# A change to a kernel

A Trainium2 kernel in Tile. Each change is traced through the code before it is run; then its result is given, and at the end why.

## The inputs

From the reference program:

~~~python
kernel_name = 'mk_adj_preln_d4_adj_64_060e91'
~~~

The reference program's inputs, by name, type and shape:

~~~text
x: float32 [4096, 64]
adj: float32 [4096, 4096]
L0_gnn_W: float32 [64, 64]
L0_gnn_b: float32 [64]
L0_gnn_scale: float32 []
L0_gnn_Wq: float32 [64, 64]
L0_gnn_bq: float32 [64]
L0_gnn_scale_q: float32 []
L0_gnn_Wk: float32 [64, 64]
L0_gnn_bk: float32 [64]
L0_gnn_scale_k: float32 []
L0_gnn_att_bias: float32 []
L0_gnn_att_scale: float32 []
L1_gnn_weight: float32 [64, 64]
L1_gnn_bias: float32 [64]
L2_gnn_t: float32 [1]
L3_gnn_W: float32 [64, 128]
~~~

## The kernel

This version passes the check below. Parts that the changes do not touch are left out, as marked.

~~~python
import random
from collections import deque
from contextlib import ExitStack
from types import SimpleNamespace
import concourse.bass as bass
import concourse.tile as tile
from concourse import mybir
from concourse.masks import make_identity
from concourse._compat import with_exitstack
F32 = mybir.dt.float32
BF16 = mybir.dt.bfloat16
FP8 = mybir.dt.float8e4
FP16 = mybir.dt.float16
I16 = mybir.dt.int16
AF = mybir.ActivationFunctionType
ALU = mybir.AluOpType
AX = mybir.AxisListType
I32 = mybir.dt.int32
PSUM = bass.MemoryType.PSUM
N = 4096
D = 64
P = 128
NT = N // P
IB = 512
NIB = N // IB
CI = IB // P
CG = 2
NG = NT // CG
EPS = 1e-5
MAX_NEIGH = 100
UP, STEP = 2.0**23, 2.0**11
V_B, V_BQK, V_BIAS, V_SC = 0, D, 3 * D, 4 * D
NV = 4 * D + 5
W_L, W_QK, W_1, W_X = 0, D, 3 * D, 4 * D
NW = 5 * D
# ... lines 36 to 45 left out
):
    nc = tc.nc
    cpool = ctx.enter_context(tc.tile_pool(name="const", bufs=1))
    vec = cpool.tile([P, NV], F32, name="vec")
# ... lines 50 to 52 left out
    w_sb = cpool.tile([P, NW], F32, name="w_sb")
    wxn_sb = cpool.tile([P, 2, D], F32, name="wxn_sb")
    def weights_in():
        for s in range(2):
            nc.sync.dma_start(out=w_sb[s * D : (s + 1) * D, :], in_=wts)
    def more_in():
        for s in range(2):
            half = slice(s * D, (s + 1) * D)
            nc.sync.dma_start(out=wxn_sb[half, 0, :], in_=wts[:, W_X : W_X + D])
            nc.sync.dma_start(out=wxn_sb[half, 1, :], in_=wnb[0:D, 0:D])
    one = cpool.tile([P, 1], F32, name="one")
    nc.vector.memset(one, 1.0)
    eps = cpool.tile([P, 1], F32, name="eps")
    nc.vector.memset(eps, EPS)
    eps_up = cpool.tile([P, 1], F32, name="eps_up")
    nc.vector.memset(eps_up, EPS / UP / UP)
    ident = cpool.tile([P, P], F32, name="ident")
    make_identity(nc, ident)
    fold = cpool.tile([P, D], F32, name="fold")
    nc.vector.tensor_tensor(fold, ident[:, 0:D], ident[:, D:P], ALU.add)
    unstep = cpool.tile([P, 3], F32, name="unstep")
    nc.vector.tensor_scalar(unstep, ident[:, 0 : 2 * 32 + 1 : 32], -1.0 / 128, None, ALU.mult)
    after = cpool.tile([P, P], BF16, name="after")
    rest = cpool.tile([P, P], BF16, name="rest")
    exp_s = cpool.tile([P, 3], F32, name="exp_s")
    nc.scalar.activation(exp_s, scal[:, 0:3], AF.Exp)
    att_a = cpool.tile([P, 1], F32, name="att_a")
    att_c = cpool.tile([P, 1], F32, name="att_c")
# ... lines 81 to 83 left out
    UNIT = 2.0 ** (127 - MAX_NEIGH)
    level = cpool.tile([P, 2], F32, name="level")
    for n, unit in enumerate((UNIT, 1.0)):
        nc.vector.memset(level[0:D, n : n + 1], unit * STEP / UP)
        nc.vector.memset(level[D:P, n : n + 1], unit / UP)
    turn_v = cpool.tile([P, 1], F32, name="turn_v")
    odd = cpool.tile([P, NIB * NT], F32, name="odd")
    nc.gpsimd.memset(odd, 0.0)
    def bc(col, r):
        return col.unsqueeze(2).to_broadcast([P, r, D])
    def over_rows(v, r):
        return v.unsqueeze(1).to_broadcast([P, r, v.shape[-1]])
    def model(general):
        sfx = "_g" if general else ""
        stack = ExitStack()
        def pool(name, bufs, on=stack, **kw):
            return on.enter_context(tc.tile_pool(name=name + sfx, bufs=bufs, **kw))
        HR = 8
        ROWS = ((16, 16), (0, 16))
        main = pool("main", 1)
        x_sb = main.tile([P, NT, D], F32, name="x_sb" + sfx)
        fa = main.tile([P, NT, D], F32, name="fa" + sfx)
        rdegs = main.tile([P, NT], F32, name="rdegs" + sfx)
        def rows_in(gr):
            r0, n = ROWS[gr]
            for r in range(r0, r0 + n, HR):
                rows = slice(r, r + HR)
                nc.sync.dma_start(out=x_sb[:, rows, :], in_=x[:, rows, :])
        rows_in(0)
        order0 = tuple(reversed(range(NIB)))
        first_cols = [g for r0, n in ROWS for g in range(r0 // CG, (r0 + n) // CG)]
        todo = [
# ... lines 116 to 118 left out
        def get_mask(mp, ib):
            masks[ib] = mp.tile([P, NT, IB], FP8, name=f"mask{ib}{sfx}")
        loaded = [0]
        def load_masks(n):
            while n and not general and loaded[0] < len(todo) and todo[loaded[0]][0] in masks:
                ib, g = todo[loaded[0]]
                nc.gpsimd.dma_start(out=masks[ib][:, g * CG : (g + 1) * CG, :], in_=adjt[ib, g])
                loaded[0] += 1
                n -= 1
        EARLY = 4
        CHECKED = 3
        parts = pool("parts", 1)
        s2a = parts.tile([P, NT, 2, D], FP16, name="s2a" + sfx)
        epi = pool("epi", 1)
        ck = None if general else pool("ck", 1)
        pm = pool("pm", 1, space=PSUM)
        mp0 = pool("mask_a", 1, side="right")
        for ib in order0[:EARLY]:
# ... lines 137 to 139 left out
        fb = kpool.tile([P, NT, D], F32, name="fb" + sfx)
        kt = kpool.tile([P, NT // 2, P], F32, name="kt" + sfx)
        def rows_tile(name, tag, on=epi, bufs=1, dtype=F32):
            return on.tile([P, CI, D], dtype, tag=name, name=f"{name}{tag}{sfx}", bufs=bufs)
        def small(name, tag, on=epi, n=CI):
            return on.tile([P, n], F32, tag=name, name=f"{name}{tag}{sfx}")
        def evacuated(ib, acc, layer, scale=None, vector=False):
            asb = epi.tile([P, IB], F32, tag="asb", name=f"asb{layer}_{ib}{sfx}", bufs=3)
            if scale is None:
                nc.scalar.copy(asb, acc)
            elif vector:
                nc.vector.tensor_scalar(asb, acc, scale, None, ALU.mult)
            elif isinstance(scale, float):
                nc.scalar.activation(asb, acc, AF.Copy, scale=scale)
            else:
                nc.scalar.activation(asb, acc, AF.Identity, scale=scale)
            return asb
        def turned(asb, b, tag):
            if b is None:
                pt = pm.tile([P, CI, D], F32, tag="pr", name=f"pt{tag}{sfx}")
            else:
                pt = bank(b, f"pt{tag}", (P, CI, D))
            for c in range(CI):
                nc.tensor.matmul(
                    pt[:, c, :], asb[:, c * P : (c + 1) * P], fold, start=True, stop=True
                )
            return pt
        def split(h, s2, rows):
            nc.gpsimd.tensor_scalar(s2[:, rows, 0, :], h, 1.0 / STEP, None, ALU.mult)
            nc.vector.scalar_tensor_tensor(
                s2[:, rows, 1, :], s2[:, rows, 0, :], -STEP, h, ALU.mult, ALU.add
            )
        def rsqrt(v, tag, on=epi, n=CI, key=""):
            y, a = (small(f"rs_{a}{key}", tag, on, n) for a in "ya")
            nc.vector.tensor_scalar(
                y.bitcast(I32), v.bitcast(I32), -0.5, 1597463007.0, ALU.mult, ALU.add
            )
            for _ in range(3):
                nc.gpsimd.tensor_tensor(a, y, y, ALU.mult)
                nc.gpsimd.tensor_tensor(a, a, v, ALU.mult)
                nc.gpsimd.tensor_scalar(a, a, -0.5, 1.5, ALU.mult, ALU.add)
                nc.gpsimd.tensor_tensor(y, y, a, ALU.mult)
            return y
        def norm(rows, h, tag, table, up=UP):
            xr = x_sb[:, rows, :]
            st = small("st", tag)
# ... lines 186 to 188 left out
            xc = rows_tile("xc", tag)
            nc.gpsimd.tensor_tensor(xc, xr, bc(st, CI), ALU.add)
            yield
            sq = rows_tile("sq", tag)
            nc.scalar.activation(sq, xc, AF.Square)
            yield
            va = small("va", tag)
            nc.vector.tensor_reduce(va, sq, AX.X, ALU.add)
            if table:
                yield
# ... lines 199 to 204 left out
            else:
# ... lines 206 to 208 left out
                yield
            nc.vector.scalar_tensor_tensor(h, xc, 0.0, bc(rs, CI), ALU.max, ALU.mult)
            yield
        jobs = deque()
        def push(job, lag):
            jobs.append([job, lag])
        def step():
            for job in list(jobs):
                if job[0] is not None and next(job[0], jobs) is jobs:
                    job[0] = None
                job[1] -= 1
                if job[1] > 0:
                    break
            while jobs and jobs[0][0] is None and jobs[0][1] <= 0:
                jobs.popleft()
        ready = {}
        def need(layer, t):
            while t // CI not in ready.setdefault(layer, set()):
                assert jobs
                step()
        def drain():
            while jobs:
                step()
        def block(ib):
            return slice(ib * CI, (ib + 1) * CI)
        def load(stream, ib, g, name):
            at = stream.tile([P, CG, IB], F32, tag="at", name=f"{name}_{ib}_{g}{sfx}")
            nc.sync.dma_start(out=at, in_=adjt[ib, g])
            return at
        checks = deque(() if general else range(NIB * NT))
        more = []
        def check(tiles=1):
            if not checks:
                return
            k = checks.popleft()
            ib, t = divmod(k, NT)
            if tiles == 2 and k % 2 == 0:
                checks.popleft()
                at = more[0].tile([P, CG, IB], F32, tag="ckw", name=f"ckw_{k}", bufs=more[1])
                nc.sync.dma_start(out=at, in_=adjt[ib, t // CG])
            else:
                at = ck.tile([P, IB], F32, tag="ck", name=f"ck_{k}", bufs=CHECKED)
                nc.sync.dma_start(out=at, in_=adjt[ib, t // CG][:, t % CG, :])
            nc.vector.scalar_tensor_tensor(
                at, at, 0.0, at, ALU.not_equal, ALU.not_equal, accum_out=odd[:, k : k + 1]
            )
# ... lines 255 to 266 left out
        brow = pro.tile([P, 3 * D], BF16, name="brow" + sfx)
        ones = pro.tile([P, P], BF16, name="ones" + sfx)
        nc.vector.memset(ones, 1.0)
        def bias_rows():
            v = vec[:, V_B : V_B + 3 * D]
            sel = pro.tile([P, 3], F32, name="sel" + sfx)
            high = pro.tile([P, 3 * D], BF16, name="high" + sfx)
            left, part = (
                pro.tile([P, 3 * D], F32, name=f"brow_{a}{sfx}") for a in ("left", "part")
            )
            total = pro.tile([P, 3 * D], F32, name="brow_sum" + sfx)
# ... lines 278 to 287 left out
        class Listing:
            HOP, TRIALS = 0.15, 2500
            def __init__(self):
                self.parts = []
            def add(self, engine, us, emit, *after, takes=(), frees=None, at=0.0):
                part = SimpleNamespace(
                    engine=engine, us=us, emit=emit, after=after, takes=takes, frees=frees, at=at,
                    n=len(self.parts), then=[], place=None,
                )
                for q in after:
                    q.then.append(part)
                self.parts.append(part)
                return part
# ... lines 301 to 349 left out
        def newton(v, tag, m):
            y, a = (small(f"n{b}{tag}", "", pro, m) for b in "ya")
            nc.vector.tensor_scalar(
                y.bitcast(I32), v.bitcast(I32), -0.5, 1597463007.0, ALU.mult, ALU.add
            )
            for _ in range(3):
                nc.vector.tensor_tensor(a, y, y, ALU.mult)
                nc.vector.scalar_tensor_tensor(a, a, -0.5, v, ALU.mult, ALU.mult)
                nc.vector.scalar_tensor_tensor(y, a, 1.5, y, ALU.add, ALU.mult)
            return y
        TURN = ("pm", "pa")
        def turn_tile(part, name, shape=(P, CI, P)):
            on, tag = (pm, "pr") if part.place == "pm" else (pa0, "pa")
            return on.tile(list(shape), F32, tag=tag, name=name + sfx)
        def before0(todo, gr, bias):
            v = SimpleNamespace()
            r0, R = ROWS[gr]
            HALF = range(R // HR)
            K, HK = R // 2, HR // 2
            lead = gr == 0
            def add(engine, us, emit, *after, **kw):
                return todo.add(engine, us, emit, *after, **kw)
            def rows(u):
                return slice(r0 + u * HR, r0 + (u + 1) * HR)
            def of(u, n=1):
                return slice(u * HR * n, (u + 1) * HR * n)
            def buffer(tag, name, shape):
                return pro.tile(shape, F32, tag=f"{tag}{gr}", name=f"{name}{gr}{sfx}")
            def numbers(name, n=1):
                return small(f"{name}{gr}", "", pro, R * n)
            def begin(_):
                v.st, v.va = numbers("st"), numbers("va")
                v.xc, v.sq = buffer("A", "xc", [P, R, D]), buffer("B", "sq", [P, R, D])
            def mean(u):
                def emit(_):
                    if u == 0:
                        begin(_)
                    nc.vector.tensor_reduce(v.st[:, of(u)], x_sb[:, rows(u), :], AX.X, ALU.add)
                return emit
            def scaled(_):
                nc.vector.tensor_scalar(v.st, v.st, -1.0 / D, None, ALU.mult)
            def centred(u):
                return lambda _: nc.vector.tensor_tensor(
                    v.xc[:, of(u), :], x_sb[:, rows(u), :], bc(v.st[:, of(u)], HR), ALU.add
                )
            def squared(to, frm, part):
                return lambda _: nc.scalar.activation(
                    getattr(v, to)[:, part, :], getattr(v, frm)[:, part, :], AF.Square
                )
            def variance(u):
                return lambda _: nc.vector.tensor_reduce(
                    v.va[:, of(u)], v.sq[:, of(u), :], AX.X, ALU.add
                )
            def roots(_):
                nc.vector.tensor_scalar(v.va, v.va, 1.0 / D, EPS, ALU.mult, ALU.add)
                v.rs = newton(v.va, f"x{gr}", R)
            def normed(u):
                return lambda _: nc.vector.scalar_tensor_tensor(
                    v.xc[:, of(u), :], v.xc[:, of(u), :], 0.0, bc(v.rs[:, of(u)], HR),
                    ALU.max, ALU.mult,
                )
# ... lines 411 to 415 left out
            xc = [add("DVE", 0.65, centred(u), last) for u in HALF]
            sq = [add("ACT", 0.62, squared("sq", "xc", of(u)), xc[u]) for u in HALF]
            va = [add("DVE", 0.64, variance(u), sq[u]) for u in HALF]
            rs = add("DVE", 2.4, roots, *va)
            xn = [add("DVE", 0.65, normed(u), rs) for u in HALF]
            def turned_half(frm, u, name):
                def emit(part):
                    frm_rows = frm(u)
                    pt = turn_tile(part, f"pt_{name}{gr}_{u}", (P, HR // 2, P))
                    for k in range(HR // 2):
                        nc.tensor.transpose(
                            pt[:, k, :],
                            frm_rows[:, 2 * k : 2 * k + 2, :].rearrange("p c d -> p (c d)"), ident,
                        )
                    setattr(v, f"pt{name}{u}", pt)
                return emit
            def laid(to, u, name):
                def emit(_):
                    if to is None:
                        into = kt[:, r0 // 2 : (r0 + R) // 2, :]
                    else:
                        if not hasattr(v, to):
                            setattr(v, to, buffer("B", to, [P, K, P]))
                        into = getattr(v, to)
                    nc.scalar.copy(into[:, u * HK : (u + 1) * HK, :], getattr(v, f"pt{name}{u}"))
                return emit
            def across(frm, name, needs, to, waits=()):
                done = []
                for u in HALF:
                    t = add("PE", 1.15, turned_half(frm, u, name), *needs[u], takes=TURN)
                    done.append(add("ACT", 0.6, laid(to, u, name), t, *waits, frees=t))
                return done
            ht = across(lambda u: v.xc[:, of(u), :], "h", [[x] for x in xn], "ht")
            def product(frm, pairs, n, first, start, name):
                w = n * D
                sets = K if n == 1 else HK
                def emit(_):
                    if start:
                        v.ps = ppro.tile([P, CG, IB], F32, tag="ps", name=f"ps_{name}{gr}{sfx}")
                        for s in range(2):
                            half = slice(s * D, (s + 1) * D)
                            nc.tensor.matmul(
                                v.ps[:, s, 0 : sets * w].rearrange("p (k d) -> p k d", d=w), ones[half, :],
                                brow[half, first : first + w].unsqueeze(1).to_broadcast([D, sets, w]),
                                start=True, stop=False, skip_group_check=True,
                            )
                    for k, pair in pairs:
                        for s in range(2):
                            half = slice(s * D, (s + 1) * D)
                            nc.tensor.matmul(
                                v.ps[:, s, k * w : (k + 1) * w], getattr(v, frm)[half, pair, :],
                                w_sb[half, first : first + w],
                                start=False, stop=True, skip_group_check=True,
                            )
                return emit
            hs = []
            for u in HALF:
                pairs = [(k, k) for k in range(u * HK, (u + 1) * HK)]
                hs.append(
                    add(
                        "PE", 1.4, product("ht", pairs, 1, W_L, u == 0, "h"), ht[u], *hs, bias,
                        **({"takes": ("ps",)} if u == 0 else {}),
                    )
                )
            def h_out(u):
                def emit(_):
                    if u == 0:
                        v.t = buffer("A", "t", [P, 2, K, D])
                    k = slice(u * HK, (u + 1) * HK)
                    nc.scalar.copy(
                        v.t[:, :, k, :], v.ps.rearrange("p s (k d) -> p s k d", d=D)[:, :, k, :]
                    )
                return emit
            th = [
                add("ACT", 0.6, h_out(u), hs[u], *ht, **({"frees": hs[0]} if u == HALF[-1] else {}))
                for u in HALF
            ]
            def times(name, frm, n):
                def emit(_):
                    sg = numbers(f"sg{name}", n)
                    nc.scalar.activation(sg, getattr(v, frm)[:, :, :, 0], AF.Sigmoid)
                    setattr(v, f"sg{name}", sg)
                return emit
            def squares(name, frm, buf, n, j):
                def emit(_):
                    if j == 0:
                        setattr(v, f"sq{name}", buffer(buf, f"sq{name}", [P, R * n, D]))
                    part = slice(j * HR, (j + 1) * HR)
                    nc.scalar.activation(
                        getattr(v, f"sq{name}")[:, part, :], getattr(v, frm + "f")[:, part, :],
                        AF.Square,
                    )
                return emit
            def time_sums(name, n, scales):
                def emit(_):
                    tm, t2 = numbers(f"tm{name}", n), numbers(f"t2{name}", n)
                    sg = getattr(v, f"sg{name}")
                    for j in range(n):
                        nc.vector.tensor_scalar(
                            tm[:, j::n], sg[:, j::n], exp_s[:, scales + j : scales + j + 1], 1.1,
                            ALU.mult, ALU.add,
                        )
                    nc.vector.tensor_tensor(t2, tm, tm, ALU.mult)
                    setattr(v, f"tm{name}", tm)
                    setattr(v, f"t2{name}", t2)
                return emit
            def norms(name, n, j):
                def emit(_):
                    if j == 0:
                        setattr(v, f"rr{name}", numbers(f"rr{name}", n))
                    part = slice(j * HR, (j + 1) * HR)
                    nc.vector.tensor_reduce(
                        getattr(v, f"rr{name}")[:, part], getattr(v, f"sq{name}")[:, part, 1:D],
                        AX.X, ALU.add,
                    )
                return emit
            def ratio(name, n):
                def emit(_):
                    rr, t2 = getattr(v, f"rr{name}"), getattr(v, f"t2{name}")
                    nc.vector.tensor_scalar(rr, rr, 1e-8, None, ALU.max)
                    nc.vector.scalar_tensor_tensor(rr, t2, -1.0, rr, ALU.add, ALU.mult)
                    y = newton(rr, f"{name}{gr}", R * n)
                    nc.vector.scalar_tensor_tensor(rr, t2, -1.0, y, ALU.add, ALU.mult)
                return emit
            def factors(name, frm, buf, n, scales, frm_parts, waits):
                def flat(_):
                    setattr(v, frm + "f", flatten(getattr(v, frm)))
                    times(name, frm + "t", n)(_)
                def flatten(t):
                    if n == 1:
                        setattr(v, frm + "t", t)
                        return t.rearrange("p s k d -> p (s k) d")
                    setattr(v, frm + "t", t.rearrange("p u s k d -> p (u s) k d"))
                    return t.rearrange("p u s k d -> p (u s k) d")
                sg = add("ACT", 0.26, flat, *frm_parts)
                tm = add("DVE", 0.2 + 0.2 * n, time_sums(name, n, scales), sg)
                sq, rr = [], []
                for j in range(n * len(HALF)):
                    sq.append(
                        add("ACT", 0.57, squares(name, frm, buf, n, j), sg, *waits, *sq[-1:])
                    )
                    rr.append(add("DVE", 0.62, norms(name, n, j), sq[-1], *rr[-1:]))
                return add("DVE", 2.8, ratio(name, n), tm, *rr)
            rh = factors("h", "t", "B", 1, 0, th, hs)
            def by_half(a):
                return a.rearrange("p (k s) d -> p s k d", s=2)
            def h_rows(u):
                def emit(_):
                    k = slice(u * HK, (u + 1) * HK)
                    rr = v.rrh.rearrange("p (s k) -> p s k", s=2)[:, :, k]
                    nc.vector.tensor_tensor(
                        by_half(fb[:, rows(u), :]), v.t[:, :, k, :],
                        rr.unsqueeze(3).to_broadcast([P, 2, HK, D]), ALU.mult,
                    )
                return emit
            def h_times(u):
                def emit(_):
                    k = slice(u * HK, (u + 1) * HK)
                    nc.scalar.copy(
                        fb[:, rows(u), 0].rearrange("p (k s) -> p s k", s=2),
                        v.tmh.rearrange("p (s k) -> p s k", s=2)[:, :, k],
                    )
                return emit
# ... lines 579 to 582 left out
            def q_out(u):
                def emit(_):
                    if u == 0:
                        v.tq = buffer("C", "tq", [P, len(HALF), 2, 2 * HK, D])
                    nc.scalar.copy(v.tq[:, u].rearrange("p s k d -> p s (k d)"), v.ps)
                return emit
# ... lines 589 to 598 left out
            def qk_rows(u, j, engine):
                def emit(_):
                    if j == 1 and u == 0:
                        v.kr = buffer("A", "kr", [P, R, D])
                    part = slice(u * 2 * HR, (u + 1) * 2 * HR)
                    r3 = v.rrq[:, part].rearrange("p (s k j) -> p s k j", s=2, j=2)[:, :, :, j]
                    to = v.kr[:, of(u), :] if j else fa[:, rows(u), :]
                    engine.tensor_tensor(
                        by_half(to),
                        v.tq[:, u].rearrange("p s (k j) d -> p s k j d", j=2)[:, :, :, j, :],
                        r3.unsqueeze(3).to_broadcast([P, 2, HK, D]), ALU.mult,
                    )
                return emit
            def qk_times(u, j):
                def emit(_):
                    part = slice(u * 2 * HR, (u + 1) * 2 * HR)
                    to = v.kr[:, of(u), :] if j else fa[:, rows(u), :]
                    nc.scalar.mul(
                        to[:, :, 0].rearrange("p (k s) -> p s k", s=2),
                        v.tmq[:, part].rearrange("p (s k j) -> p s k j", s=2, j=2)[:, :, :, j],
                        (-1.0, 1.0)[j],
                    )
                return emit
            kr, krw, fq = [], [], {}
            for u in HALF:
                kr.append(add("DVE", 0.65, qk_rows(u, 1, nc.vector), rq, *kr))
                krw.append(add("ACT", 0.23, qk_times(u, 1), kr[u]))
            for u in reversed(HALF):
                if lead:
                    q = add("DVE", 0.65, qk_rows(u, 0, nc.vector), rq)
                else:
                    q = add("POOL", 1.35, qk_rows(u, 0, nc.gpsimd), rq)
                fq[u] = add("ACT", 0.23, qk_times(u, 0), q)
            ktd = across(lambda u: v.kr[:, of(u), :], "k", [[x] for x in krw], None)
            return hw, fq, ktd
        def count_constants():
            tmp = epi.tile([P, 2, P], F32, tag="sup", name="tri")
            tri, diag = tmp[:, 0, :], tmp[:, 1, :]
            nc.gpsimd.memset(tri, 1.0)
            nc.gpsimd.affine_select(
                out=tri,
                in_=tri,
# ... lines 641 to 646 left out
            yield
            nc.vector.tensor_scalar(diag, ident, float(MAX_NEIGH * 128), None, ALU.mult)
            nc.vector.scalar_tensor_tensor(after, tri, -128.0, diag, ALU.mult, ALU.add)
            nc.vector.tensor_scalar(rest, after, -1.0, -128.0, ALU.mult, ALU.add)
            yield
            wn = wxn_sb[:, 1, :]
            size = epi.tile([P, D], F32, tag="sq", name="wn_size")
            nc.vector.scalar_tensor_tensor(size, wn, -1.0, wn, ALU.mult, ALU.max)
            lanes = epi.tile([P, P], F32, tag="res", name="wn_lanes")
            nc.gpsimd.memset(lanes, 1.0)
            yield
            pw = pm.tile([P, D], F32, tag="pr", name="pw")
            nc.tensor.matmul(pw, lanes[0:D, :], size[0:D, :], start=True, stop=True)
            yield
            bound, steps, turn = (small(f"wn_{a}", "", epi, 1) for a in ("b", "s", "t"))
            nc.vector.tensor_reduce(bound, pw, AX.X, ALU.max)
            nc.vector.tensor_scalar(bound, bound, 8.0, 2.0**-100, ALU.mult, ALU.max)
            EXP = 2.0**23
            nc.vector.tensor_scalar(
                steps.bitcast(I32), bound.bitcast(I32), 1.0 / EXP, 0.0, ALU.mult, ALU.add
            )
            nc.vector.tensor_scalar(
                turn.bitcast(I32), steps.bitcast(I32), -EXP, 278.0 * EXP, ALU.mult, ALU.add
            )
            nc.vector.tensor_scalar(
                turn_v.bitcast(I32), steps.bitcast(I32), EXP, -EXP, ALU.mult, ALU.add
            )
            nc.vector.tensor_scalar(wn, wn, turn, None, ALU.mult)
        stream0 = pool("stream0", 1, l0) if general else None
        spare, turn = [], [0]
        qts = {}
        def queries_turned(ib, pt):
            for c in range(CI):
                for s in range(2):
                    nc.tensor.matmul(
                        pt[s * D : (s + 1) * D, c, :], fa[:, ib * CI + c, :], ident,
                        start=True, stop=True, skip_group_check=True,
                    )
        def queries_laid(ib, pt):
            qt = work.tile([P, IB], F32, tag="qt", name=f"qt_{ib}{sfx}", bufs=2)
            nc.scalar.copy(qt, pt.rearrange("p c i -> p (c i)"))
            qts[ib] = qt
        def queries(ib):
            for _ in range(9):
                yield
            pt = pm.tile([P, CI, P], F32, tag="pr", name=f"pq_{ib}{sfx}")
            queries_turned(ib, pt)
            yield
            queries_laid(ib, pt)
        def rows0(ib, asb):
            tag = f"0_{ib}"
            rows = block(ib)
            yield
            yield
            pt = turned(asb, None, tag)
            yield
            sup = rows_tile("sup", tag)
            nc.scalar.copy(sup, pt)
            sq = rows_tile("sq", tag)
            nc.scalar.activation(sq, pt, AF.Square)
            yield
            inn = small("inn", tag)
            nc.vector.tensor_reduce(inn, sq, AX.X, ALU.add)
            nc.vector.scalar_tensor_tensor(inn, sq[:, :, 0], -2.0, inn, ALU.mult, ALU.add)
            nc.vector.scalar_tensor_tensor(inn, inn, -1.0, inn, ALU.mult, ALU.max)
            nc.vector.tensor_scalar(inn, inn, 1e-8, None, ALU.max)
            rs = rsqrt(inn, tag)
            nc.gpsimd.tensor_tensor(sup, sup, bc(rs, CI), ALU.mult)
            nc.gpsimd.tensor_tensor(x_sb[:, rows, :], x_sb[:, rows, :], sup, ALU.add)
            yield
            yield
            h = fa[:, rows, :]
            yield from norm(rows, h, tag, False)
            split(h, s2a, rows)
            ready.setdefault(1, set()).add(ib)
            nc.gpsimd.tensor_tensor(
                x_sb[:, rows, :], x_sb[:, rows, :], over_rows(bias1, CI), ALU.add
            )
        def scores(ib, g):
            turn[0] = (turn[0] + 1) % 3
            on = spare[0] if spare and turn[0] == 0 else pp
            ps = on.tile([P, CG, IB], F32, tag="pp", name=f"ps_{ib}_{g}{sfx}")
            for c in range(CG):
                half = slice(c * D, (c + 1) * D)
                nc.tensor.matmul(
                    ps[:, c, :], kt[half, g, :], qts[ib][half, :], start=True, stop=True
                )
            return ps
        def sigmoids(ps):
            nc.scalar.activation(ps, ps, AF.Sigmoid, bias=att_c, scale=att_a)
        def masked(ib, g, ps):
            att = work.tile(
                [P, CG, IB], F32, tag="att", name=f"att_{ib}_{g}{sfx}", bufs=2 if general else 3
            )
            mask = masks[ib][:, g * CG : (g + 1) * CG, :]
            if general:
                at = load(stream0, ib, g, "at0")
                nc.vector.tensor_tensor(att, ps, at, ALU.mult)
                nc.vector.tensor_scalar(mask, at, 0.0, None, ALU.not_equal, saturate=False)
            else:
                nc.vector.tensor_tensor(att, ps, mask, ALU.mult)
            return att
        def gather(acc, lhs, g, rhs, at):
            for c in range(CG):
                t = g * CG + c
                nc.tensor.matmul(
                    acc[c * D : (c + 1) * D, :], lhs[:, t, :], rhs[:, c, :],
                    start=(at == 0), stop=(at == NG - 1), skip_group_check=True,
                )
        def first_rows_and_block():
            listing = Listing()
            add = listing.add
            bias = add("POOL", 3.8, lambda _: bias_rows(), at=6.5)
            for n in range(0 if general else len(todo) * EARLY // NIB * 5 // 8):
                add("POOL", 0.56, lambda _: load_masks(1), at=2.2 * max(n - 5, 0))
            made = [before0(listing, gr, bias) for gr in range(len(ROWS))]
            v = SimpleNamespace(att=[], pt={}, acc=None, at=0)
            asked = {}
            last = NIB - 1
            def turn_q(ib):
                def emit(part):
                    v.pt[ib] = turn_tile(part, f"pq_{ib}")
                    queries_turned(ib, v.pt[ib])
                return emit
            for ib in (last, last - 1):
                hw, fq, ktd = made[0]
                q = add(
                    "PE", 1.2, turn_q(ib), fq[max(fq)], *asked.values(), takes=TURN
                )
                asked[ib] = add(
                    "ACT", 0.6, lambda _, ib=ib: queries_laid(ib, v.pt[ib]), q, frees=q
                )
            def make_room(_):
                v.acc = pa0.tile([P, IB], F32, tag="pa", name=f"acc0_{last}{sfx}")
            room = add("PE", 0.0, make_room, asked[last], takes=("pa",))
            scored, spread = [], []
            for n, (ib, g) in enumerate(todo[: NG + 2]):
                gr = next(i for i, (r0, m) in enumerate(ROWS) if r0 <= g * CG < r0 + m)
                hw, fq, ktd = made[gr]
                u = (g * CG - ROWS[gr][0]) // HR
                tile = SimpleNamespace(ib=ib, g=g)
                begun = n >= NG
                def emit_scores(_, tile=tile):
                    tile.ps = scores(tile.ib, tile.g)
                def emit_masked(_, tile=tile):
                    tile.att = masked(tile.ib, tile.g, tile.ps)
                    v.att.append((tile.ib, tile.g, tile.att))
                def emit_gather(_, tile=tile):
                    gather(v.acc, fb, tile.g, tile.att, v.at)
                    v.at += 1
                sc = add(
                    "PE", 1.0, emit_scores, ktd[u], asked[ib], *(scored if begun else ()),
                    takes=("pp0", "pp1"),
                )
                sg = add("ACT", 1.2, lambda _, tile=tile: sigmoids(tile.ps), sc)
                mu = add(
                    "DVE", 1.25, emit_masked, sg, *(spread if begun else ()), frees=sc,
                    takes=("att0", "att1") if general else ("att0", "att1", "att2"),
                )
                if begun:
                    continue
                scored.append(sc)
                spread.append(mu)
                add("PE", 1.0, emit_gather, mu, hw[u], room, frees=mu)
            listing.run(("pm", "pa", "ps", "pp0", "pp1", "att0", "att1", "att2"))
            return v.acc, v.att[-2:]
        with tc.manual_schedule():
            acc, late = first_rows_and_block()
            push(rows0(order0[0], evacuated(order0[0], acc, 0)), 10)
            pro_stack.close()
            mp1 = pool("mask_b", 1, side="right")
            for ib in order0[EARLY:]:
                get_mask(mp1, ib)
            spare.append(pool("pp1", 1, l0, space=PSUM))
            if not general:
                push(count_constants(), 1)
            asking = iter(())
            def on():
                step()
                next(asking, None)
            for k in range(NG + 2, len(todo) + 2, 2):
                now = []
                for d in range(2):
# ... lines 830 to 834 left out
                    load_masks(1)
                    if d == 0 and not general:
                        on()
                if k % 8:
                    check()
                for n, (ib, g, att) in enumerate(late):
                    at = (k - 2 + n) % NG
                    if at == 0:
                        acc = pa0.tile([P, IB], F32, tag="pa", name=f"acc0_{ib}{sfx}")
                        if ib > 0:
                            asking = queries(ib - 1)
                    gather(acc, fb, g, att, at)
                    if at == NG - 1:
                        push(rows0(ib, evacuated(ib, acc, 0)), 10)
                late = now
                on()
# ... lines 851 to 856 left out
        if not general:
            late_parts = pool("parts_b", 1)
            s2b = late_parts.tile([P, NT, 2, D], FP16, name="s2b")
        l1 = ExitStack()
        work1 = pool("work1", 1, l1)
        banks = pool("banks", 1, space=PSUM)
        def bank(b, name, shape=(P, IB)):
            return banks.tile(list(shape), F32, tag=f"bank{b}", name=name + sfx)
        SUMS = (2, 5, 6, 0, 1)
        sums_begun = [0]
        def next_sum(layer, ib):
            sums_begun[0] += 1
            return bank(SUMS[(sums_begun[0] - 1) % len(SUMS)], f"acc{layer}_{ib}")
        def flagged(flag):
            bad = small("bad", "")[:, 0:1]
            nc.vector.tensor_reduce(bad, odd, AX.X, ALU.add)
            for _ in range(6):
                yield
            pf = pm.tile([P, CI], F32, tag="pr", name="pf")
            nc.tensor.matmul(pf[0:1, 0:1], bad, one, start=True, stop=True)
            yield
            nc.vector.tensor_scalar(flag, pf[0:1, 0:1], 1.0, None, ALU.min)
        def rows1(ib, asb):
# ... lines 880 to 883 left out
            pt = pm.tile([P, CI, D], F32, tag="pr", name=f"pr{tag}{sfx}")
# ... lines 885 to 900 left out
        if not general:
            csb = late_parts.tile([P, IB], F32, name="csb")
            nc.gpsimd.memset(csb, 0.0)
        def degrees_of(blocks):
            yield
            n = len(blocks)
            pd = pm.tile([P, CI, n], F32, tag="pr", name=f"pd_{blocks[0]}")
# ... lines 908 to 917 left out
        def count(cnt, ib, t, which):
            nc.tensor.matmul(
                cnt, which, masks[ib][:, t, :],
                start=(t == NT - 1 and which is after), stop=True, skip_group_check=True,
            )
        def both(s2, t):
            return s2[:, t, :, :].rearrange("p k d -> p (k d)")
        GROUPS = ((0, 1, 2), (3, 4, 5), (6, 7))
        FILLED, FIRST = 3, 24
# ... lines 927 to 943 left out
        def weights(blocks, cnts, t):
            ws = []
            for s, (cnt, ib) in enumerate(zip(cnts, blocks)):
                w = work1.tile([P, IB], I16, tag=f"w{s}", name=f"w_{ib}_{t}{sfx}", bufs=3)
                if s == 1 and len(blocks) > 2:
                    nc.vector.tensor_scalar(w, cnt, 0.0, None, ALU.max)
                else:
                    nc.scalar.activation(w, cnt, AF.Relu)
                ws.append(w.bitcast(BF16))
            return ws
        with tc.manual_schedule():
# ... lines 955 to 973 left out
            for blocks in GROUPS:
                cnts = [bank(s, f"cnt_{ib}") for s, ib in enumerate(blocks)]
                last = blocks is GROUPS[-1]
                for t in reversed(range(NT)):
# ... lines 978 to 980 left out
                    if last:
                        fill(1)
                    if late is not None:
                        products(*late)
                    if last:
                        fill(1)
                    for cnt, ib in zip(cnts, blocks):
                        if t > 0 or not general:
                            count(cnt, ib, t, rest)
                    if t == 0 and not general:
                        for s, cnt in enumerate(cnts):
                            lane = slice(32 * s, 32 * s + 1)
                            if s == 1:
                                nc.vector.tensor_copy(csb[lane, :], cnt[lane, :])
                            else:
                                nc.scalar.copy(csb[lane, :], cnt[lane, :])
                    late = (blocks, t, ws)
                    check()
# ... lines 999 to 1008 left out
        if general:
            stream2 = pool("stream2", 2, l2)
            own_sb = epi2.tile([P, NT, D], F32, name="own" + sfx)
            v_sb3 = epi2.tile([P, NT, D], F32, name="v3" + sfx)
        if not general:
            more[:] = pool("ck2", 1, l2), 4
        beats, often = [0], [True, False, True, False, False]
        def beat():
            step()
            beats[0] += 1
            if often[beats[0] % len(often)]:
                check(2)
        def products23(acc, ib, ts, s2, rows32, layer):
            if general:
                for g in range(NG):
                    gather(acc, rows32, g, load(stream2, ib, g, f"at{layer}"), g)
                return
            for t in ts:
                need(layer, t)
                nc.tensor.matmul(
                    acc, both(s2, t), masks[ib][:, t, :],
                    start=(t == 0), stop=(t == NT - 1), skip_group_check=True,
                )
                if t % 4 == 3:
                    beat()
        def sums(layer, s2, rows32, done, begun, lead, split):
            for ib in range(0 if general else lead):
                if ib not in begun:
                    begun[ib] = next_sum(layer, ib)
                    products23(begun[ib], ib, list(range(split)), s2, rows32, layer)
            for ib in range(NIB):
                if ib in begun:
                    acc = begun[ib]
                    products23(acc, ib, list(range(split, NT)), s2, rows32, layer)
                else:
                    acc = next_sum(layer, ib)
                    products23(acc, ib, list(range(NT)), s2, rows32, layer)
                done(ib, acc)
                if general:
                    drain()
        def rows2(ib, asb):
            tag = f"2_{ib}"
            rows = block(ib)
            xr, h = x_sb[:, rows, :], fa[:, rows, :]
            yield
            yield
            pt = turned(asb, 3, tag)
            yield
            prod = rows_tile("prod", tag, epi2)
            nc.vector.tensor_tensor(prod, pt, h, ALU.mult)
            yield
            outer = small("inn", tag)
            nc.vector.tensor_reduce(outer, prod, AX.X, ALU.add)
            nc.vector.tensor_scalar(outer, outer, -0.01 / UP, 1.0, ALU.mult, ALU.add)
            yield
            nc.gpsimd.tensor_tensor(xr, xr, bc(outer, CI), ALU.add)
            yield
            h3 = rows_tile("sup", tag)
            yield from norm(rows, h3, tag, True, 1.0)
            pt = bank(4, f"ph{tag}", (P, CI, P))
            for c in range(CI // 2):
                nc.tensor.transpose(
                    pt[:, c, :], h3[:, 2 * c : 2 * c + 2, :].rearrange("p c d -> p (c d)"), ident
                )
            yield
            ht = epi2.tile([P, CI // 2, P], F32, tag="ht", name=f"ht{tag}{sfx}")
            nc.scalar.copy(ht, pt[:, 0 : CI // 2, :])
            yield
            pn = [bank(3 + s, f"pn{tag}_{s}", (P, 2 * CI, D)) for s in range(2)]
            for c in range(CI):
                s, k = c % 2, c // 2
                half = slice(s * D, (s + 1) * D)
                nc.tensor.matmul(
                    pn[s][:, 2 * k : 2 * k + 2, :].rearrange("p s d -> p (s d)"), ht[half, k, :],
                    wxn_sb[half, :, :].rearrange("p s d -> p (s d)"), start=True, stop=True,
                )
            yield
            own = (own_sb if general else fa)[:, rows, :]
            v = v_sb3[:, rows, :] if general else rows_tile("v", tag, epi2)
            for s in range(2):
                nc.scalar.copy(own[:, s::2, :], pn[s][:, 0 : CI : 2, :])
                nc.scalar.copy(v[:, s::2, :], pn[s][:, 1 : CI : 2, :])
            yield
            if not general:
                split(v, s2a, rows)
                ready.setdefault(3, set()).add(ib)
        def rows3(ib, asb):
            tag = f"3_{ib}"
            rows = block(ib)
            yield
            yield
            pt = turned(asb, 3 + ib % 2, tag)
            yield
            y = rows_tile("y", tag, epi2, 2)
            nc.vector.tensor_tensor(y, pt, bc(rdegs[:, rows], CI), ALU.mult)
            yield
            own = (own_sb if general else fa)[:, rows, :]
            nc.gpsimd.tensor_tensor(y, y, own, ALU.add)
            yield
            nc.vector.scalar_tensor_tensor(y, y, 0.0, x_sb[:, rows, :], ALU.max, ALU.add)
            (nc.sync if ib == NIB - 1 else nc.gpsimd).dma_start(out=out[:, rows, :], in_=y)
        def degrees(ib):
            pd = bank(3, f"pdg_{ib}", (P, CI))
            for g in range(NG):
                at = load(stream2, ib, g, "atd")
                for c in range(CI):
                    for d in range(CG):
                        nc.tensor.matmul(
                            pd[:, c : c + 1], at[:, d, c * P : (c + 1) * P], one,
                            start=(g == 0 and c == 0 and d == 0), stop=(g == NG - 1 and d == CG - 1),
                            skip_group_check=True,
                        )
            to = rdegs[:, block(ib)]
            nc.vector.tensor_scalar(to, pd, 1.0, None, ALU.max)
            nc.vector.reciprocal(to, to)
            nc.vector.tensor_scalar(to, to, turn_v, None, ALU.mult)
        flag = None
        sums_level = 1.0 / UP if general else level[:, 1:2]
        with tc.manual_schedule():
            def done2(ib, acc):
                push(rows2(ib, evacuated(ib, acc, 2, sums_level)), 6)
            def done3(ib, acc):
                nonlocal flag
                push(rows3(ib, evacuated(ib, acc, 3, sums_level)), 1)
                if ib == NIB - 2 and not general:
                    while checks:
                        check(2)
                    flag = cpool.tile([1, 1], I32, name="flag")
                    push(flagged(flag), 1)
            while ahead and not general:
                left = len(ahead)
                fill(4)
                clock[0] += len(ahead) == left
                beat()
            sums(2, s2b, fa, done2, begun2, 5, FIRST)
            if general:
                for ib in range(NIB):
                    degrees(ib)
            often[:] = [True, False]
            sums(3, s2a, v_sb3, done3, {}, 3, FIRST)
            drain()
        l2.close()
        stack.close()
        return flag
    flag = model(False)
    any_odd = nc.values_load(flag[0:1, 0:1], min_val=0, max_val=1)
    with tc.If(any_odd > 0):
        model(True)
def kernel(
    x, adj, L0_gnn_W, L0_gnn_b, L0_gnn_scale, L0_gnn_Wq, L0_gnn_bq, L0_gnn_scale_q,
    L0_gnn_Wk, L0_gnn_bk, L0_gnn_scale_k, L0_gnn_att_bias, L0_gnn_att_scale,
    L1_gnn_weight, L1_gnn_bias, L2_gnn_t, L3_gnn_W,
):
    import numpy as np
    import concourse.bacc as bacc
    from concourse.bass_utils import run_bass_kernel_spmd
    def arr(a):
        return np.asarray(a)
# ... lines 1167 to 1174 left out
    arrays = {
        "x_dram": arr(x).reshape(NT, P, D).transpose(1, 0, 2),
        "adjt_dram": arr(adj).reshape(NIB, IB, NG, CG, P).transpose(0, 2, 4, 3, 1),
        "vecs_dram": np.concatenate([arr(v).reshape(-1) for v in vecs]).reshape(1, NV),
        "wts_dram": np.concatenate(
# ... lines 1180 to 1187 left out
    arrays = {k: np.ascontiguousarray(v) for k, v in arrays.items()}
    nc = bacc.Bacc("TRN2", target_bir_lowering=False, num_devices=1)
    args = [
        nc.dram_tensor(k, v.shape, mybir.dt.from_np(v.dtype), kind="ExternalInput").ap()
        for k, v in arrays.items()
    ]
    args.append(nc.dram_tensor("out_dram", (P, NT, D), F32, kind="ExternalOutput").ap())
# ... lines 1195 to 1200 left out
~~~

## The check

Each version is built for the chip and then run in the instruction-level simulator with its race detector on. The run must end, and the outputs must be finite and agree with the reference within bounds. A version can fail by a data race, a semaphore race, a deadlock, NaN or inf, wrong values, a read of memory that it has not written, or a refusal by the build. The simulator fills memory that was never written with NaN and refuses most reads of bytes that still belong to an earlier tile. Tile gives a tile its slot at its first write; tiles of one tag take their slots in the order in which the code first writes them, while other ready work may be reordered; a deadlock over slots is found when the kernel is built.

## Change 1, to the kernel above

~~~diff
--- before.py
+++ after.py
@@ -154,16 +154,25 @@
             else:
                 nc.scalar.activation(asb, acc, AF.Identity, scale=scale)
             return asb
-        def turned(asb, b, tag):
+        def turned(asb, b, tag, adding=False):
+            shape = (P, CI, D if adding else P)
             if b is None:
-                pt = pm.tile([P, CI, D], F32, tag="pr", name=f"pt{tag}{sfx}")
+                pt = pm.tile(list(shape), F32, tag="pr", name=f"pt{tag}{sfx}")
             else:
-                pt = bank(b, f"pt{tag}", (P, CI, D))
+                pt = bank(b, f"pt{tag}", shape)
             for c in range(CI):
-                nc.tensor.matmul(
-                    pt[:, c, :], asb[:, c * P : (c + 1) * P], fold, start=True, stop=True
-                )
+                part = asb[:, c * P : (c + 1) * P]
+                if adding:
+                    nc.tensor.matmul(pt[:, c, :], part, fold, start=True, stop=True)
+                else:
+                    nc.tensor.transpose(pt[:, c, :], part, ident)
             return pt
+        def halves_added(to, asb, pt):
+            v = asb.rearrange("p (c i) -> p c i", c=CI)
+            nc.scalar.copy(v, pt)
+            yield
+            nc.gpsimd.tensor_tensor(to, v[:, :, 0:D], v[:, :, D:P], ALU.add)
+            yield
         def split(h, s2, rows):
             nc.gpsimd.tensor_scalar(s2[:, rows, 0, :], h, 1.0 / STEP, None, ALU.mult)
             nc.vector.scalar_tensor_tensor(
@@ -479,7 +488,7 @@
                 )
             def h_out(u):
                 def emit(_):
-                    if u == 0:
+                    if not hasattr(v, "t"):
                         v.t = buffer("A", "t", [P, 2, K, D])
                     k = slice(u * HK, (u + 1) * HK)
                     nc.scalar.copy(
@@ -676,15 +685,19 @@
         spare, turn = [], [0]
         qts = {}
         def queries_turned(ib, pt):
-            for c in range(CI):
-                for s in range(2):
-                    nc.tensor.matmul(
-                        pt[s * D : (s + 1) * D, c, :], fa[:, ib * CI + c, :], ident,
-                        start=True, stop=True, skip_group_check=True,
-                    )
+            for k in range(CI // 2):
+                c = ib * CI + 2 * k
+                nc.tensor.transpose(
+                    pt[:, k, :], fa[:, c : c + 2, :].rearrange("p c d -> p (c d)"), ident
+                )
         def queries_laid(ib, pt):
             qt = work.tile([P, IB], F32, tag="qt", name=f"qt_{ib}{sfx}", bufs=2)
-            nc.scalar.copy(qt, pt.rearrange("p c i -> p (c i)"))
+            to = qt.rearrange("p (k c i) -> p k c i", k=CI // 2, c=2)
+            for c in range(2):
+                for s in range(2):
+                    nc.scalar.copy(
+                        to[s * D : (s + 1) * D, :, c, :], pt[c * D : (c + 1) * D, 0 : CI // 2, :]
+                    )
             qts[ib] = qt
         def queries(ib):
             for _ in range(9):
@@ -701,9 +714,9 @@
             pt = turned(asb, None, tag)
             yield
             sup = rows_tile("sup", tag)
-            nc.scalar.copy(sup, pt)
+            yield from halves_added(sup, asb, pt)
             sq = rows_tile("sq", tag)
-            nc.scalar.activation(sq, pt, AF.Square)
+            nc.scalar.activation(sq, sup, AF.Square)
             yield
             inn = small("inn", tag)
             nc.vector.tensor_reduce(inn, sq, AX.X, ALU.add)
@@ -771,10 +784,10 @@
             for ib in (last, last - 1):
                 hw, fq, ktd = made[0]
                 q = add(
-                    "PE", 1.2, turn_q(ib), fq[max(fq)], *asked.values(), takes=TURN
+                    "PE", 0.6, turn_q(ib), fq[max(fq)], *asked.values(), takes=TURN
                 )
                 asked[ib] = add(
-                    "ACT", 0.6, lambda _, ib=ib: queries_laid(ib, v.pt[ib]), q, frees=q
+                    "ACT", 1.5, lambda _, ib=ib: queries_laid(ib, v.pt[ib]), q, frees=q
                 )
             def make_room(_):
                 v.acc = pa0.tile([P, IB], F32, tag="pa", name=f"acc0_{last}{sfx}")
@@ -1055,7 +1068,8 @@
             pt = turned(asb, 3, tag)
             yield
             prod = rows_tile("prod", tag, epi2)
-            nc.vector.tensor_tensor(prod, pt, h, ALU.mult)
+            yield from halves_added(prod, asb, pt)
+            nc.vector.tensor_tensor(prod, prod, h, ALU.mult)
             yield
             outer = small("inn", tag)
             nc.vector.tensor_reduce(outer, prod, AX.X, ALU.add)
@@ -1097,10 +1111,13 @@
             rows = block(ib)
             yield
             yield
-            pt = turned(asb, 3 + ib % 2, tag)
+            final = ib == NIB - 1
+            pt = turned(asb, 3 + ib % 2, tag, final)
             yield
             y = rows_tile("y", tag, epi2, 2)
-            nc.vector.tensor_tensor(y, pt, bc(rdegs[:, rows], CI), ALU.mult)
+            if not final:
+                yield from halves_added(y, asb, pt)
+            nc.vector.tensor_tensor(y, pt if final else y, bc(rdegs[:, rows], CI), ALU.mult)
             yield
             own = (own_sb if general else fa)[:, rows, :]
             nc.gpsimd.tensor_tensor(y, y, own, ALU.add)
~~~

### Trace

1. The diff, in order:
 - `turned` gains `adding`. The default now makes a [P, CI, P] tile (tag `pr` of `pm`, or a `bank` tile) with four transposes by `ident`. With `adding=True` it keeps the `fold` matmuls.
 - `halves_added` is new: an ACT copy of `pt` into `asb`, a yield, a Pool add of the two halves into `to`, a yield.
 - `h_out` makes `v.t` at whichever half comes first.
 - `queries_turned` does two transposes instead of eight matmuls, and `queries_laid` does four copies into `qt`.
 - `rows0` fills `sup` by `halves_added` and squares `sup`.
 - Two `add` durations change, 1.2 to 0.6 and 0.6 to 1.5.
 - `rows2` fills `prod` by `halves_added`, then multiplies in SBUF.
 - `rows3` does the same into `y`, except for the last block.

2. Shapes and values of `turned`. CI = 4, P = 128, fp32: 4·128·4 = 2048 bytes, exactly one bank. `pt[:, c, i]` holds row i of `asb` at column c·128 + p. The fold was `ident[:, 0:D] + ident[:, D:P]`, so the old output d was partition d plus partition 64 + d. The new `v[:, :, 0:D] + v[:, :, D:P]` forms the same sum. Input, output and identity are all fp32. The Trainium skill keeps GpSimd off PSUM, and the Pool add reads only `asb`, which is SBUF. Values hold.

3. Queries. For k = 0, `fa[:, c:c+2, :]` flattened is 128 columns, and its transpose puts row c on partitions 0..63 and row c+1 on 64..127. The copy with c = 1, s = 0 takes partitions 64..127 of `pt[:, 0:2, :]` (64 x 2 x 128) into `to[0:64, :, 1, :]`, columns 128..255 and 384..511. The four (c, s) pairs cover all 128 partitions and 512 columns of `qt`. Only `pt[:, 0:2, :]` is read, and both slices are written. No unwritten read.

4. `h_out`. Is `v.t` always made before use? Each half tests `hasattr(v, "t")`, and no other printed line sets it on that namespace; whichever half is emitted first creates it. The planner body is left out, but either order of the halves works. Closed.

5. How long does `asb` stay live? It has tag `asb` with `bufs=3`. Formerly its last reader was the PE in `turned`, at the third resumption of a rows0, rows2 or rows3 job. Now `nc.scalar.copy(v, pt)` comes at the fourth resumption and the Pool add reading `v` at the fifth. Life grows by two steps everywhere except the last block of layer 3. Each place with a push must be checked against slot reuse.

6. Layer 0. The main loop calls `on()` twice per trip (k advances by 2), and a block has NG = 16 groups, so 8 trips and about 16 steps. A lag of 10 opens the next job well in time. The job starts with two empty yields, `turned` at 3, copy at 4, add at 5. The next `asb` is written about 16 steps later and there are three slots. No conflict.

7. Layer 2. `sums(2, s2b, fa, done2, begun2, 5, FIRST)` has lead 5 and split 24. Blocks 0..4 are begun over t = 0..23 in advance, and SUMS has only five banks, so no more are open. Each of these then runs `list(range(24, 32))`, with `beat()` at t = 27 and t = 31: two steps per block, after which `done2` evacuates and pushes with lag 6. `need(2, t)` has already been satisfied for every t up to 31 by block 0, so blocks 1..4 take no extra steps.

8. Steps by hand, counting from `done2(0)`, which writes asb(0):
 - Steps 1, 2: job 0 resumptions 1, 2; lag 5, 4; the loop breaks. `done2(1)` writes asb(1).
 - Steps 3, 4: job 0 does `turned`, then the copy. `done2(2)` writes asb(2). All three slots are held.
 - Step 5: job 0 does the Pool add, the last read of asb(0).
 - Step 6: lag of job 0 reaches 0, so there is no break; job 1 gets resumption 1, its lag becomes 5, break. `done2(3)` writes asb(3) in the slot of asb(0), whose last reader is already issued.
 - Step 7: job 1 resumption 2. Step 8: job 1 resumption 3, `turned(asb, 3, tag)`.
 - `done2(4)` writes asb(4), the fifth tile, which needs the slot of asb(1).

9. Is the last reader of asb(1) issued by then? In the old code it was `turned` at step 8, just before `done2(4)`. In the new code the copy of job 1 falls at step 9 and its Pool add at step 10, both after the write of asb(4). Left-over rows1 jobs ahead in the deque could only delay job 1 further, since `step` serves the front first and breaks on a positive lag.

10. Could another slot serve? asb(2) is released later still (job 2 starts at step 11 at the earliest), and asb(3) later again. Could the order be changed? The code is inside `tc.manual_schedule()`, and both operations concerned are ACT ones: `evacuated` with an AP scale and `vector=False` uses `nc.scalar.activation`, and the copy of job 1 is `nc.scalar.copy(v, pt)`. ScalarE is a strict FIFO by the Trainium skill's PSUM page. The write of asb(4) waits for the Pool add of job 1; that add waits for the ACT copy; the copy stands behind the write of asb(4). That is a cycle.

11. Remaining places. In `rows3` the pushes have lag 1, so jobs all advance at each step. Blocks 0..2 give two beats each and block 3 gives eight, so three slots may suffice there. `y` has two buffers and is written once per job before it is read. The last block's `adding` path keeps the old shape and fold. `prod` is written by Pool before DVE multiplies it in place, a tracked dependency. None of these produces an earlier failure.

12. Weighing. Arithmetic, shapes and engine access hold. The slot cycle over `asb` at block 4 of layer 2 follows from fixed counts and does not depend on timing. The one doubt is how left-out lines affect the step count before `done2(0)`, and they can only add delay. The forecast is a deadlock over slots, found at the build.

Verdict before the run: it deadlocks (chance of passing: 8 in 100).

### Result

The version deadlocked.

~~~text
DeadlockException: Deadlock detected!
Tile asb2_4_4533 (needed by I-4534, InstActivation from kernel.py::155) is waiting for a slot of tag 'asb' of pool 'epi' (bufs=3); all of that tag's slots are held by asb2_1_4479, asb2_2_4499, asb2_3_4514.
Tile ckw_182_4695 (needed by I-4696, InstDMACopy from kernel.py::257) is waiting for a slot of tag 'ckw' of pool 'ck2' (bufs=4); all of that tag's slots are held by ckw_174_4563, ckw_176_4599, ckw_178_4621, ckw_180_4673.
Tile pt2_2_4582 (needed by I-4583, InstMatmult from kernel.py::168) is waiting for a slot of tag 'bank3' of pool 'banks' (bufs=1); all of that tag's slots are held by pt2_1_4528.
If the tiles on a line above must be live at the same time, raise bufs= for their tag or give some of them another tag.
  line 1212, in kernel: with tile.TileContext(nc) as tc:
~~~

## Trying a fix

Steps 8 to 10 found it: asb2_4 waits on ACT for asb2_1, released only by job 1's later copy and Pool add. pt2_2 on bank3 follows. In rows2, asb can end with the transposes; rows0 and rows3 have steps enough.

~~~diff
--- before.py
+++ after.py
@@ -1069,5 +1069,6 @@
             yield
             prod = rows_tile("prod", tag, epi2)
-            yield from halves_added(prod, asb, pt)
+            nc.scalar.copy(prod, pt[:, :, 0:D])
+            nc.vector.tensor_tensor(prod, prod, pt[:, :, D:P], ALU.add)
             nc.vector.tensor_tensor(prod, prod, h, ALU.mult)
             yield
~~~

The transposes at resumption 3 again read asb last, so asb2_1 is released by work issued at step 8, before asb2_4. Both readers of pt and the multiply fall in resumption 4, which restores the old step count without more SBUF. The DVE add has one PSUM input and forms the same sum. The remaining risk is a fault hidden behind this one: bank 3 against ACT order, or the longer asb life in layer 3. Both look closed by the counts. Chance of passing: 85 in 100.

The patched version passed the check.

The run confirms that ending the life of `asb` in `rows2` at the transposes removes the cycle, and that `rows0` and `rows3` build with three slots. The patch cures the fault, though it was not run on a chip. It gives up part of the change: layer 2 no longer uses `halves_added`, its addition moves from Pool to DVE, and DVE reads PSUM again. The transposes stay.

## Why change 1 failed

The deciding rule is that a rotating slot is free only after its tile's last use, read or write. With the hand-set order inside `tc.manual_schedule()` and ScalarE strictly FIFO, a use that is, or depends on, an ACT copy behind the write that wants the slot closes a cycle.

Before the change, PE was the last reader of `asb`. Its matmuls in `turned` were issued before the write that needed their slot, and no later ACT instruction stood between them and the release.

On a chip. The build stops while the instructions are being ordered, so no program exists and nothing reaches a chip.

The trace in hindsight. Steps 8 to 10 decided it and hold: the fifth write of `asb` comes after step 8, the copy and the addition of job 1 at 9 and 10.

Step 5 is false in "Life grows by two steps everywhere except the last block of layer 3": layer 1 does not grow either, since `rows1` makes its own `pt` with `pm.tile` and the diff leaves it untouched.

Step 12's "they can only add delay" rested on left-out lines; the result settles that they did not avert the cycle. Step 11's "three slots may suffice" for layer 3 was open while the build stopped in layer 2. The patched version bears it out, with lag 1 and `bufs=3` unchanged.

To carry over. When a change adds a later use of a rotating tile, a read or a write, in a hand-ordered pipeline, recount the steps from each tile's first write to its last use against `bufs`. Check also whether that use, or an instruction it depends on, sits on the same in-order engine behind the write that wants the slot.
